# A change to a kernel

A Trainium2 kernel in raw Bass. Each change is traced through the code before it is run; then its result is given, and at the end why.

## The inputs

From the reference program:

~~~python
kernel_name = 'mk_adj_resnorm_d4_adj_r2_60d617'
~~~

The reference program's inputs, by name, type and shape:

~~~text
x: float32 [4096, 256]
adj: float32 [4096, 4096]
L0_gnn_W1: float32 [512, 256]
L0_gnn_b1: float32 [256]
L0_gnn_W2: float32 [512, 256]
L0_gnn_b2: float32 [256]
L1_gnn_W: float32 [8, 256, 32]
L1_gnn_b: float32 [8, 32]
L2_gnn_W1: float32 [128, 256]
L2_gnn_b1: float32 [128]
L2_gnn_W2: float32 [256, 128]
L2_gnn_b2: float32 [256]
L3_gnn_W: float32 [256, 256]
L3_gnn_b: float32 [256]
~~~

## The kernel

This version passes the check below. Parts that the changes do not touch are left out, as marked.

~~~python
from contextlib import ExitStack
import concourse.bass as bass
from concourse import mybir
F32 = mybir.dt.float32
F16 = mybir.dt.float16
F8 = mybir.dt.float8e4
U32 = mybir.dt.uint32
U8 = mybir.dt.uint8
BF16 = mybir.dt.bfloat16
I32 = mybir.dt.int32
ALU = mybir.AluOpType
ACT = mybir.ActivationFunctionType
AXX = mybir.AxisListType.X
P = 128
N = 4096
D = 256
TILES = N // P
GROUP = 512
GROUPS = N // GROUP
GT = GROUP // P
CT = 4
CHUNKS = TILES // CT
CW = CT * GROUP
GD = GT * D
KD = D // P
RAW = 4
CUT = 2
A_UP = 4096.0
F_UP = 256.0
W_UP = 1024.0
DOWN = 1.0 / (F_UP * W_UP)
LN_EPS = 1e-5
DEG_EPS = 1e-8
PAIR = 2
LOADS = CHUNKS // PAIR
CONV1, CONV2, HEADS, NORM, LAST = range(5)
LAYERS = 5
def gnn_kernel(nc, x, xT, adjT, diag, diagT, w1, w2, wh, w2a, w2b, w3, b1, b2, bh, b2a, b2b, b3, out):
# ... lines 39 to 41 left out
    with ExitStack() as ctx:
        def sb(name, shape, dt):
            return ctx.enter_context(nc.sbuf_tensor(name, shape, dt))
        def ps(name, shape):
            return ctx.enter_context(nc.psum_tensor(name, shape, F32))
        def sem(name):
            return ctx.enter_context(nc.semaphore(name))
# ... lines 49 to 58 left out
        agg = sb("agg", [P, KD, GROUP], F32)
# ... lines 60 to 71 left out
        odd_ones = sb("odd_ones", [P, 2], F32)
        odd_sum = sb("odd_sum", [P, 1], F32)
        one_value = sb("one_value", [1, 1], I32)
        w1_s = sb("w1_s", [P, 2, 2 * KD, D], F16)
        w2_s = sb("w2_s", [P, 2, 2 * KD, D], F16)
# ... lines 77 to 117 left out
        masks = nc.dram_tensor("masks", (GROUPS, LOADS, P, PAIR, CW), U8, kind="Internal").ap()
# ... lines 119 to 122 left out
        weights_set = sem("weights_set")
# ... lines 124 to 132 left out
        odd_summed = sem("odd_summed")
        one_value_set = sem("one_value_set")
        left = sem("left")
        class Signals:
            def __init__(self, way):
# ... lines 138 to 144 left out
                self.half0_done = sem(f"{way}_half0_done")
                self.half_out = [sem(f"{way}_half0_out"), sem(f"{way}_half1_out")]
                self.fhi_set = sem(f"{way}_fhi_set")
                self.flo_set = sem(f"{way}_flo_set")
# ... lines 149 to 191 left out
        def tail_of(l, g):
            if is_first(g):
                return l - 1, GROUPS - 1
            return l, g - 1
        def is_first(g):
            return isinstance(g, int) and g == 0
        def free(eng, semaphore, count):
            if not is_first(count):
                eng.wait_ge(semaphore, count)
        def steady(eng, *values):
            held = [v if isinstance(v, int) else eng.snap(eng.to_reg(v)) for v in values]
            eng.wait_ge(consts_set, 1)
            return held
        def rows(t, g):
            return t[:, bass.ds(g * GT, GT)]
        def layer(eng, s, l, group):
            group(s, l, 0)
            group(s, l, 1)
            with eng.Fori(2, GROUPS) as g:
                group(s, l, g)
        def run(eng, group, last, decided, again):
            layer(eng, by_mask, CONV1, group)
            decided()
            eng.wait_ge(one_value_set, 1)
            flag = eng.value_load(one_value[0:1, 0:1], min_val=0, max_val=1)
            with eng.If(flag == 1):
                for l in range(CONV2, LAYERS):
                    layer(eng, by_mask, l, group)
                last(by_mask, LAST, GROUPS - 1)
            with eng.Else():
                eng.drain()
                eng.nop().then_inc(left, 1)
                eng.wait_ge(left, 5)
                again()
                for l in range(LAYERS):
                    layer(eng, by_parts, l, group)
                last(by_parts, LAST, GROUPS - 1)
        def nothing():
            pass
        def summed(s, l, g, c):
            if l == CONV2:
                return s.col_step, g * (CHUNKS + 1) + c + 1
            if l == HEADS and c < CHUNKS - 1:
                return s.col_step, GROUPS * (CHUNKS + 1) + g * (TILES - 1) + (c + 1) * CT
            if l == HEADS:
                return s.col_set, GROUPS + g + 1
            return s.chunk_used, 0
        block = ctx.enter_context(nc.Block())
        @block.gpsimd
        def _(pool):
# ... lines 242 to 249 left out
            nc.gpsimd.affine_select(out=ident_up[:], in_=ident_up[:], compare_op=ALU.not_equal, fill=A_UP,
                                    base=0, pattern=[[-1, P]], channel_multiplier=1).then_inc(consts_set, 1)
            pool.wait_ge(one_value_set, 1)
            flag = pool.value_load(one_value[0:1, 0:1], min_val=0, max_val=1)
            with pool.If(flag == 0):
                pool.drain()
# ... lines 256 to 258 left out
            def load_raw(s, l, g, c):
                k = (l * GROUPS + g) * CHUNKS + c
                if s is by_mask and not (is_first(g) and c < RAW):
                    sp.wait_ge(mask_made, k - RAW + 1)
                    sp.wait_ge(equal_counted, k - RAW + 1)
                if s is by_parts and not (l == 0 and is_first(g) and c < RAW):
                    read, count = summed(s, l, g, c - RAW) if c >= RAW else summed(s, *tail_of(l, g), c + CHUNKS - RAW)
                    done, count, g = steady(sp, k - RAW + 1, count, g)
                    sp.wait_ge(s.hi_cut, done)
                    sp.wait_ge(s.lo_cut, done)
                    free(sp, read, count)
                sp.dma_start(raw[:, c % RAW, :], adjT[g, c]).then_inc(s.raw_in[c % RAW], 16)
            def store_mask(g, c):
                made, g = steady(sp, g * CHUNKS + c + 1, g)
                sp.wait_ge(mask_made, made)
                sp.dma_start(masks[g, c // PAIR, :, c % PAIR, :], mask_made_ring[:, c % RAW, :].bitcast(U8)).then_inc(
                    mask_out[c % RAW], 16)
            def load_mask(s, l, g, q):
                tl, tg = tail_of(l, g)
                if tl >= CONV2:
                    read, count = summed(s, tl, tg, (q + 1) * PAIR - 1)
                    used, count, g = steady(sp, (tl * GROUPS + tg) * CHUNKS + (q + 1) * PAIR, count, g)
                    sp.wait_ge(s.chunk_used, used)
                    free(sp, read, count)
                sp.dma_start(mask_in_ring[:, q].bitcast(U8), masks[g, q]).then_inc(mask_in[q], 16)
            def load_side(s, g):
                free(sp, s.side_lo_set, g)
                sp.dma_start(w[:].rearrange("p a b -> p (a b)").rearrange("p (k n) -> p k n", k=KD),
                             xT_t[g]).then_inc(s.side_in, 16)
            def load_x_again(s, g):
                if is_first(g):
                    sp.wait_ge(s.side_lo_set, GROUPS)
                else:
                    sp.wait_ge(s.v_set, GROUPS + g)
                sp.dma_start(x_in[:], x_t[g]).then_inc(s.x_again_in, 16)
            def store(s, g):
                sp.wait_ge(s.out_set, g + 1)
                sp.dma_start(out_t[g], u[:]).then_inc(s.out_written, 16)
            def tail(s, tl, tg, c):
                if tl == CONV1 and c == 0:
                    load_side(s, tg)
                if tl == CONV2 and c == 0:
                    load_x_again(s, tg)
                if tl == LAST and c == 5:
                    store(s, tg)
# ... lines 304 to 331 left out
            def last(s, tl, tg):
                for c in range(CHUNKS):
                    tail(s, tl, tg, c)
                sp.wait_ge(s.out_written, 16 * GROUPS)
            def decided():
                for c in range(CHUNKS - 3, CHUNKS):
                    store_mask(GROUPS - 1, c)
                sp.wait_ge(equal_counted, GROUPS * CHUNKS)
                for i in range(RAW):
                    sp.wait_ge(mask_out[i], 16 * (CHUNKS // RAW))
                for q in range(LOADS):
                    load_mask(by_mask, CONV2, 0, q)
                for i in range(RAW):
                    sp.wait_ge(mask_out[i], 16 * GROUPS * (CHUNKS // RAW))
            def again():
                for q in range(LOADS):
                    sp.wait_ge(mask_in[q], 16)
            run(sp, group, last, decided, again)
        WEIGHTS = 16 * 12
        @block.tensor
        def _(pe):
            def products(s, l, g, c, ready, count, terms):
# ... lines 354 to 358 left out
                for h in range(2):
                    if c == 0 and not (l == CONV1 and is_first(g)):
                        if h == 1:
                            steady(pe)
                        pe.wait_ge(s.half_out[h], emptied)
                    for t in range(CT):
                        m = c * CT + t
# ... lines 366 to 383 left out
            def own_features(g, j, o, start, stop):
                for n, part in enumerate((f_hi, f_lo)):
                    own = part[:, NORM % 2, bass.ds(g * GT + j, 1), 0:P].rearrange("p a b -> p (a b)")
                    last = nc.tensor.matmul(o, own, ident_up[:], start=start and n == 0, stop=stop and n == 1)
                return last
            def stream(s, l, g, c):
                k = (l * GROUPS + g) * CHUNKS + c
                def parts_ready(count):
                    pe.wait_ge(s.hi_cut, count)
                    pe.wait_ge(s.lo_cut, count)
                def made_ready(count):
                    pe.wait_ge(mask_made, count)
                def mask_ready(count):
                    pe.wait_ge(mask_in[c // PAIR], count)
                if s is by_parts:
                    upper, lower = a_hi[:, c % CUT, :], a_lo[:, c % CUT, :]
                    products(s, l, g, c, parts_ready, k + 1, [(f_hi, upper), (f_hi, lower), (f_lo, upper)])
                elif l == CONV1:
                    mask = mask_made_ring[:, c % RAW, :]
                    products(s, l, g, c, made_ready, k + 1, [(f_hi, mask), (f_lo, mask)])
                else:
                    mask = mask_in_ring[:, c // PAIR, c % PAIR, :]
                    products(s, l, g, c, mask_ready, 16 * ((l - CONV2) * GROUPS + g + 1), [(f_hi, mask), (f_lo, mask)])
            def turn_own(s, tg):
                pe.wait_ge(s.side_lo_set, 3 * GROUPS)
                free(pe, s.own_out, tg)
                for j in range(GT):
                    last = own_features(tg, j, p_turn[:, 0, j * P:(j + 1) * P], start=True, stop=True)
                last.then_inc(s.own_turned, 1)
            def turn_hidden(s, tg):
                if is_first(tg):
                    pe.wait_ge(consts_set, 3)
                pe.wait_ge(s.side_lo_set, GROUPS + tg)
                for h in range(KD):
                    for j in range(GT):
                        for part in (f_hi, f_lo):
                            own = part[:, 1, bass.ds(tg * GT + j, 1), h * P:(h + 1) * P].rearrange("p a b -> p (a b)")
                            last = nc.tensor.matmul(p_turn[:, h, j * P:(j + 1) * P], own, ident_up[:],
                                                    start=part is f_hi, stop=part is f_lo)
                last.then_inc(s.turned, 1)
            def turn_new(s, tg):
                pe.wait_ge(s.x_new, GROUPS + tg + 1)
                pe.wait_ge(s.side_lo_set, 2 * GROUPS + tg)
                for h in range(KD):
                    for j in range(GT):
                        last = nc.tensor.transpose(p_turn[:, h, j * P:(j + 1) * P], u[:, j, h * P:(h + 1) * P], ident[:])
                last.then_inc(s.turned, 1)
            def times(o, rows_hi, rows_lo, weights, start, stop):
                nc.tensor.matmul(o, rows_hi, weights[0], start=start, stop=False)
                nc.tensor.matmul(o, rows_hi, weights[1], start=False, stop=False)
                return nc.tensor.matmul(o, rows_lo, weights[0], start=False, stop=stop)
            def product(s, tl, tg):
                n = tl * GROUPS + tg
                pe.wait_ge(s.agg_lo_set, n + 1)
                free(pe, s.v_set, n)
                if tl == CONV1:
                    pe.wait_ge(weights_set, len(staged))
                if tl in (CONV1, CONV2):
                    pe.wait_ge(s.side_lo_set, n + 1)
                weights = {CONV1: w1_s, CONV2: w2_s, HEADS: wh_s, NORM: w2b_s, LAST: w3_s}[tl]
                parts = [(agg_hi, agg_lo, k) for k in range(1 if tl == NORM else KD)]
                if tl in (CONV1, CONV2):
                    parts = [(side_hi, side_lo, k) for k in range(KD)] + parts
                for j in range(GT):
                    at = slice(j * P, (j + 1) * P)
                    for i, (hi, lo, k) in enumerate(parts):
                        last = times(p_y[:, j, :], hi[:, k, at], lo[:, k, at], (weights[:, 0, i], weights[:, 1, i]),
                                     start=(i == 0), stop=(i == len(parts) - 1))
                last.then_inc(s.y_done, 1)
            def hidden(s, tg):
                pe.wait_ge(s.side_lo_set, 2 * GROUPS + tg + 1)
                free(pe, s.w_part, tg)
                for j in range(GT):
                    at = slice(j * P, (j + 1) * P)
                    for k in range(KD):
                        last = times(p_h[:, j, :], side_hi[:, k, at], side_lo[:, k, at], (w2a_s[:, 0, k], w2a_s[:, 1, k]),
                                     start=(k == 0), stop=(k == KD - 1))
                last.then_inc(s.h_done, 1)
            def columns(s, tl, tg):
                n = (tl - CONV2) * GROUPS + tg
                pe.wait_ge(s.col_set, n + 1)
                if is_first(n):
                    pe.wait_ge(consts_set, 1)
                free(pe, s.deg_set, tg if tl == CONV2 else GROUPS)
                if tl == HEADS:
                    free(pe, s.adj_r_set, tg)
                for j in range(GT):
                    last = nc.tensor.matmul(p_col[:, j:j + 1], col[:, j * P:(j + 1) * P], ones[:], start=True, stop=True)
                last.then_inc(s.col_done, 1)
            def tail(s, tl, tg, c):
                if tl in (CONV2, HEADS) and c == 0:
                    columns(s, tl, tg)
                if tl == CONV2 and c == 0:
                    turn_hidden(s, tg)
                if tl == NORM and s is by_mask and c == 0:
                    turn_own(s, tg)
                if tl >= 0 and c == (3 if tl == NORM else 2):
                    product(s, tl, tg)
                if tl == HEADS and c == 5:
                    turn_new(s, tg)
                if tl == HEADS and c == 6:
                    hidden(s, tg)
            def group(s, l, g):
                for c in range(CHUNKS):
                    stream(s, l, g, c)
                    tail(s, *tail_of(l, g), c)
            def last(s, tl, tg):
                for c in range(CHUNKS):
                    tail(s, tl, tg, c)
            def decided():
                pe.wait_ge(odd_counted, 1)
                nc.tensor.matmul(p_h[0:1, 0, 0:2], ones[:], odd_ones[:], start=True, stop=True).then_inc(odd_summed, 1)
            run(pe, group, last, decided, nothing)
        @block.scalar
        def _(act):
            def first_features(s, c):
                act.wait_ge(s.x_piece_in[c], 16)
                nc.scalar.activation(f_hi[:, 0, c * GT:(c + 1) * GT, :], xs[:, c * GT:(c + 1) * GT, :], ACT.Copy,
                                     scale=F_UP).then_inc(s.fhi_set, 1)
            def stream(s, l, g, c):
                k = (l * GROUPS + g) * CHUNKS + c
                came = 16 * ((l * GROUPS + g) * (CHUNKS // RAW) + c // RAW + 1)
                if s is by_parts:
                    act.wait_ge(s.raw_in[c % RAW], came)
                    if not (l == 0 and is_first(g) and c < CUT):
                        act.wait_ge(s.chunk_used, k - CUT + 1)
                    nc.scalar.activation(a_hi[:, c % CUT, :], raw[:, c % RAW, :], ACT.Copy, scale=A_UP).then_inc(s.hi_cut, 1)
                elif l == CONV1:
                    came, used, written, read = steady(act, came, k - RAW + 1, 16 * (g * (CHUNKS // RAW) + c // RAW), g)
                    act.wait_ge(s.raw_in[c % RAW], came)
                    if not (is_first(g) and c < RAW):
                        act.wait_ge(s.chunk_used, used)
                        act.wait_ge(mask_out[c % RAW], written)
                    if c == 0:
                        free(act, surplus_added, read)
                    nc.scalar.activation(mask_made_ring[:, c % RAW, :], raw[:, c % RAW, :].bitcast(U32), ACT.Sign,
                                         saturate=False, accum_out=counts[:, 0, c:c + 1]).then_inc(mask_made, 1)
            def cut_weights():
                act.wait_ge(weights_in, WEIGHTS)
                for stage, cut_into in staged:
                    nc.scalar.activation(cut_into[:, 0].rearrange("p k n -> p (k n)"), stage, ACT.Copy,
                                         scale=W_UP).then_inc(weights_hi_set, 1)
            def tail(s, tl, tg, c):
                if tl < 0:
                    return
                n = tl * GROUPS + tg
                wide = D if tl == NORM else GROUP
                if c == 0:
                    act.wait_ge(s.half0_done, n + 1)
                    if tl == CONV1 and is_first(tg):
                        act.wait_ge(weights_set, len(staged))
                    free(act, s.agg_lo_set, n)
                    nc.scalar.activation(agg[:, 0, 0:wide], main[0][:, 0:wide], ACT.Copy,
                                         scale=1.0 if s is by_mask else 1.0 / A_UP).then_inc(s.half_out[0], 1)
                    if s is by_mask:
                        act.wait_ge(s.chunk_used, CHUNKS * (n + 1))
                        second = agg[:, 0, D:2 * D] if tl == NORM else agg[:, 1, :]
                        nc.scalar.activation(second, main[1][:, 0:wide], ACT.Copy).then_inc(s.half_out[1], 1)
                    if tl == NORM and s is by_mask:
                        act.wait_ge(s.own_turned, tg + 1)
                        act.wait_ge(s.h_done, GROUPS)
                        act.wait_ge(s.agg_set, n)
                        nc.scalar.activation(side[:, 0, :], p_turn[:, 0, :], ACT.Copy, scale=1.0 / A_UP).then_inc(s.own_out, 1)
                if c == 1:
                    if tl == CONV1:
                        act.wait_ge(s.side_in, 16 * (tg + 1))
                        if is_first(tg):
                            act.wait_ge(weights_set, len(staged))
                        free(act, s.y_done, n)
                        nc.scalar.activation(side_hi.rearrange("p k n -> p (k n)"), w[:].rearrange("p a b -> p (a b)"),
                                             ACT.Copy, scale=F_UP).then_inc(s.side_hi_set, 1)
                    if tl == CONV2:
                        act.wait_ge(s.turned, tg + 1)
                        act.wait_ge(s.y_done, n)
                        nc.scalar.activation(side_hi, p_turn[:], ACT.Copy, scale=1.0 / A_UP).then_inc(s.side_hi_set, 1)
                    if s is by_mask:
                        act.wait_ge(s.agg_set, n + 1)
                    else:
                        act.wait_ge(s.half_out[1], n + 1)
                    free(act, s.y_done, n)
                    if tl == NORM:
                        nc.scalar.activation(agg_hi[:, 0, :], agg[:, 0, :], ACT.Copy).then_inc(s.agg_hi_set, 1)
                    else:
                        nc.scalar.activation(agg_hi[:], agg[:], ACT.Copy).then_inc(s.agg_hi_set, 1)
                if tl == CONV1 and c == 3:
                    act.wait_ge(s.v_set, n + 1)
                    nc.scalar.activation(rows(xs, tg), v[:], ACT.Relu).then_inc(s.relu_set, 1)
                    nc.scalar.activation(f_hi[:, 1, bass.ds(tg * GT, GT), :], v[:], ACT.Relu, scale=F_UP).then_inc(s.fhi_set, 1)
                if tl == CONV2 and c == 2:
                    act.wait_ge(s.root_in, tg + 1)
                    nc.scalar.activation(root[:], sums[:], ACT.Sqrt, bias=zero[:]).then_inc(s.root_set, 1)
                if tl >= CONV2 and c == (4 if tl == NORM else 3):
                    act.wait_ge(s.mv_set, (tl - CONV2) * GROUPS + tg + 1)
                    nc.scalar.activation(std[:], mv[:, :, 1:2].rearrange("p a b -> p (a b)"), ACT.Sqrt,
                                         bias=ln_eps[:]).then_inc(s.std_set, 1)
                if tl == CONV2 and c == 4:
                    act.wait_ge(s.x_new, tg + 1)
                    nc.scalar.activation(f_hi[:, 0, bass.ds(tg * GT, GT), :], rows(xs, tg), ACT.Copy,
                                         scale=F_UP).then_inc(s.fhi_set, 1)
                if tl == HEADS and c == 4:
                    act.wait_ge(s.x_new, GROUPS + tg + 1)
                    nc.scalar.activation(rows(xs, tg), u[:], ACT.Copy).then_inc(s.x_kept, 1)
                if tl == HEADS and c == 5:
                    act.wait_ge(s.turned, GROUPS + tg + 1)
                    act.wait_ge(s.y_done, 2 * GROUPS)
                    free(act, s.h_done, tg)
                    nc.scalar.activation(side_hi, p_turn[:], ACT.Copy, scale=F_UP).then_inc(s.side_hi_set, 1)
                if tl in (HEADS, NORM) and c == (6 if tl == HEADS else 5):
                    act.wait_ge(s.w_set, (tl - HEADS) * GROUPS + tg + 1)
                    wide = P if tl == HEADS else D
                    nc.scalar.activation(f_hi[:, (tl + 1) % 2, bass.ds(tg * GT, GT), 0:wide], w[:, :, 0:wide], ACT.Copy,
                                         scale=F_UP).then_inc(s.fhi_set, 1)
            def group(s, l, g):
                if l == CONV1 and is_first(g):
                    act.wait_ge(consts_set, 1)
                for c in range(CHUNKS):
                    if l == CONV1 and is_first(g):
                        first_features(s, c)
                    stream(s, l, g, c)
                    if s is by_mask and l == CONV1 and is_first(g) and c == CHUNKS - 1:
                        cut_weights()
                    tail(s, *tail_of(l, g), c)
            def last(s, tl, tg):
                for c in range(CHUNKS):
                    tail(s, tl, tg, c)
            run(act, group, last, nothing, nothing)
        @block.vector
        def _(dve):
            def cut_low(dst, src, upper, up):
                return nc.vector.scalar_tensor_tensor(out=dst, in0=src, scalar=up, in1=upper,
                                                      op0=ALU.mult, op1=ALU.subtract)
            def first_features(s, c):
                at = slice(c * GT, (c + 1) * GT)
                dve.wait_ge(s.x_piece_in[c], 16)
                dve.wait_ge(s.fhi_set, c + 1)
                cut_low(f_lo[:, 0, at, :].rearrange("p a b -> p (a b)"), xs[:, at, :].rearrange("p a b -> p (a b)"),
                        f_hi[:, 0, at, :].rearrange("p a b -> p (a b)"), F_UP).then_inc(s.flo_set, 1)
            def stream(s, l, g, c):
                k = (l * GROUPS + g) * CHUNKS + c
                came = 0
                if s is by_parts:
                    chunk = raw[:, c % RAW, :]
                    dve.wait_ge(s.raw_in[c % RAW], 16 * ((l * GROUPS + g) * (CHUNKS // RAW) + c // RAW + 1))
                    dve.wait_ge(s.hi_cut, k + 1)
                    if not (l == 0 and is_first(g) and c < CUT):
                        dve.wait_ge(s.chunk_used, k - CUT + 1)
                    cut_low(a_lo[:, c % CUT, :], chunk, a_hi[:, c % CUT, :], A_UP).then_inc(s.lo_cut, 1)
                elif l == CONV1:
                    chunk = raw[:, c % RAW, :].rearrange("p (t n) -> p t n", t=CT)
                    values = value_cols[:, bass.ds(g * GROUP, GROUP)].unsqueeze(1).to_broadcast([P, CT, GROUP])
                    scrap = colw[:, 0:CW // 2].bitcast(BF16).rearrange("p (t n) -> p t n", t=CT)
                    dve.wait_ge(s.raw_in[c % RAW], 16 * (g * (CHUNKS // RAW) + c // RAW + 1))
                    free(dve, equal_counted, k)
                    if c == 0:
                        free(dve, surplus_added, g)
                    nc.vector.scalar_tensor_tensor(out=scrap, in0=chunk, scalar=1.0, in1=values, op0=ALU.mult,
                                                   op1=ALU.is_equal,
                                                   accum_out=counts[:, 1, c:c + 1],
                                                   ).then_inc(equal_counted, 1)
                    if c == CHUNKS - 1:
                        dve.wait_ge(equal_counted, k + 1)
                        dve.wait_ge(mask_made, k + 1)
                        if is_first(g):
                            nc.vector.tensor_tensor(surplus[:], counts[:, 0, :], counts[:, 1, :], ALU.subtract).then_inc(surplus_added, 1)
                        else:
                            nc.vector.tensor_tensor(counts[:, 0, :], counts[:, 0, :], counts[:, 1, :], ALU.subtract).then_inc(surplus_found, 1)
                            dve.wait_ge(surplus_found, g)
                            nc.vector.tensor_tensor(surplus[:], surplus[:], counts[:, 0, :], ALU.add).then_inc(surplus_added, 1)
                else:
                    chunk = mask_in_ring[:, c // PAIR, c % PAIR, :]
                    came = 16 * ((l - CONV2) * GROUPS + g + 1)
                if l == CONV2:
                    n = g * (CHUNKS + 1)
                    if c == 0:
                        came, read = steady(dve, came, g) if s is by_mask else (came, g)
                        if s is by_mask:
                            dve.wait_ge(mask_in[c // PAIR], came)
                        free(dve, s.col_set, read)
                        nc.vector.tensor_copy(colw[:], chunk).then_inc(s.col_step, 1)
                    else:
                        came, before = steady(dve, came, n + c) if s is by_mask else (came, n + c)
                        if s is by_mask:
                            dve.wait_ge(mask_in[c // PAIR], came)
                        dve.wait_ge(s.col_step, before)
                        nc.vector.tensor_tensor(colw[:], colw[:], chunk, ALU.add).then_inc(s.col_step, 1)
                    if c == CHUNKS - 1:
                        dve.wait_ge(s.col_step, n + CHUNKS)
                        nc.vector.tensor_tensor(colw[:, 0:2 * GROUP], colw[:, 0:2 * GROUP], colw[:, 2 * GROUP:],
                                                ALU.add).then_inc(s.col_step, 1)
                        dve.wait_ge(s.col_step, n + CHUNKS + 1)
                        free(dve, s.col_done, g)
                        nc.vector.tensor_tensor(col[:], colw[:, 0:GROUP], colw[:, GROUP:2 * GROUP],
                                                ALU.add).then_inc(s.col_set, 1)
                if l == HEADS:
                    n = GROUPS * (CHUNKS + 1) + g * (TILES - 1)
                    dve.wait_ge(s.r_set, c + 1 if is_first(g) else GROUPS)
                    for t in range(CT):
                        m = c * CT + t
                        part = chunk[:, t * GROUP:(t + 1) * GROUP]
                        r = r_norm[:, m:m + 1]
                        came, before, read = steady(dve, came, n + m, GROUPS + g) if s is by_mask else (came, n + m, GROUPS + g)
                        if s is by_mask and t == 0:
                            dve.wait_ge(mask_in[c // PAIR], came)
                        if m == 0:
                            dve.wait_ge(s.col_set, read)
                            nc.vector.tensor_scalar(colw[:, 0:GROUP], part, r, None, ALU.mult).then_inc(s.col_step, 1)
                        elif m < TILES - 1:
                            dve.wait_ge(s.col_step, before)
                            nc.vector.scalar_tensor_tensor(out=colw[:, 0:GROUP], in0=part, scalar=r, in1=colw[:, 0:GROUP],
                                                           op0=ALU.mult, op1=ALU.add).then_inc(s.col_step, 1)
                        else:
                            dve.wait_ge(s.col_step, before)
                            dve.wait_ge(s.col_done, read)
                            nc.vector.scalar_tensor_tensor(out=col[:], in0=part, scalar=r, in1=colw[:, 0:GROUP],
                                                           op0=ALU.mult, op1=ALU.add).then_inc(s.col_set, 1)
            def bias(t):
                return t[:].unsqueeze(1).to_broadcast([P, GT, t.shape[1]])
            def inverse_root(dst, value, eps, guess, scrap, step, n, done):
                nc.vector.scalar_tensor_tensor(out=scrap, in0=value, scalar=eps, in1=guess, op0=ALU.add,
                                               op1=ALU.mult).then_inc(step, 1)
                dve.wait_ge(step, 2 * n + 1)
                nc.vector.scalar_tensor_tensor(out=scrap, in0=scrap, scalar=-0.5, in1=guess, op0=ALU.mult,
                                               op1=ALU.mult).then_inc(step, 1)
                dve.wait_ge(step, 2 * n + 2)
                nc.vector.scalar_tensor_tensor(out=dst, in0=scrap, scalar=1.5, in1=guess, op0=ALU.add,
                                               op1=ALU.mult).then_inc(done, 1)
            def norm(s, tl, tg, dst):
                n = (tl - CONV2) * GROUPS + tg
                dve.wait_ge(s.v_set, tl * GROUPS + tg + 1)
                for j in range(GT):
                    last = nc.vector.bn_stats(stats[:, j, :], v[:, j, :])
                last.then_inc(s.stats_set, 1)
                now, = steady(dve, n + 1)
                dve.wait_ge(s.stats_set, now)
                for j in range(GT):
                    last = nc.vector.bn_aggr(mv[:, j, :], stats[:, j, :])
                last.then_inc(s.mv_set, 1)
                dve.wait_ge(s.std_set, n + 1)
                nc.vector.reciprocal(guess[:], std[:]).then_inc(s.guess_set, 1)
                dve.wait_ge(s.guess_set, n + 1)
                inverse_root(rstd[:].unsqueeze(2), mv[:, :, 1:2], LN_EPS, guess[:].unsqueeze(2), scrap[:].unsqueeze(2),
                             s.newton, n, s.rstd_set)
                dve.wait_ge(s.rstd_set, n + 1)
                for j in range(GT):
# ... lines 728 to 730 left out
            def cut_w(s, tl, tg):
                wide = P if tl == HEADS else D
                dve.wait_ge(s.fhi_set, (tl + 1) * GROUPS + tg + 1)
                nc.vector.scalar_tensor_tensor(out=f_lo[:, (tl + 1) % 2, bass.ds(tg * GT, GT), 0:wide],
                                               in0=w[:, :, 0:wide], scalar=F_UP,
                                               in1=f_hi[:, (tl + 1) % 2, bass.ds(tg * GT, GT), 0:wide],
                                               op0=ALU.mult, op1=ALU.subtract).then_inc(s.flo_set, 1)
            def cut_weights():
                for i, (stage, cut_into) in enumerate(staged):
                    dve.wait_ge(weights_hi_set, i + 1)
                    cut_low(cut_into[:, 1].rearrange("p k n -> p (k n)"), stage,
                            cut_into[:, 0].rearrange("p k n -> p (k n)"), W_UP).then_inc(weights_set, 1)
            def v_from_y(first):
                return nc.vector.scalar_tensor_tensor(out=v[:], in0=p_y[:], scalar=DOWN, in1=first, op0=ALU.mult, op1=ALU.add)
            def v_from_scaled_y(scale, tg):
                for j in range(GT):
                    last = nc.vector.scalar_tensor_tensor(out=v[:, j, :], in0=p_y[:, j, :], scalar=scale[:, bass.ds(tg * GT + j, 1)],
                                                          in1=v[:, j, :], op0=ALU.mult, op1=ALU.add)
                return last
            def tail(s, tl, tg, c):
# ... lines 751 to 754 left out
                if c == 0 and s is by_parts:
# ... lines 756 to 758 left out
                    second = agg[:, 0, D:2 * D] if tl == NORM else agg[:, 1, :]
                    nc.vector.tensor_scalar(second, main[1][:, 0:wide], 1.0 / A_UP, None, ALU.mult).then_inc(s.half_out[1], 1)
                if c == 0 and s is by_mask:
                    dve.wait_ge(s.half_out[0], n + 1)
                    dve.wait_ge(s.half_out[1], n + 1)
                    value = value_cols[:, bass.ds(tg * GROUP, GROUP)]
                    if tl == NORM:
                        nc.vector.tensor_tensor(agg[:, 0, :], agg[:, 0, :], value, ALU.mult).then_inc(s.agg_part, 1)
                        dve.wait_ge(s.agg_part, tg + 1)
                        dve.wait_ge(s.own_out, tg + 1)
                        nc.vector.tensor_tensor(agg[:, 0, :], agg[:, 0, :], side[:, 0, :], ALU.add).then_inc(s.agg_set, 1)
                    else:
                        nc.vector.tensor_tensor(agg[:], agg[:], value.unsqueeze(1).to_broadcast([P, KD, GROUP]),
                                                ALU.mult).then_inc(s.agg_set, 1)
                if c == 1:
                    if tl == CONV1:
                        dve.wait_ge(s.side_hi_set, n + 1)
                        cut_low(side_lo.rearrange("p k n -> p (k n)"), w[:].rearrange("p a b -> p (a b)"),
                                side_hi.rearrange("p k n -> p (k n)"), F_UP).then_inc(s.side_lo_set, 1)
                    if tl == CONV2:
                        dve.wait_ge(s.side_hi_set, n + 1)
                        cut_low(side_lo, p_turn[:], side_hi, 1.0 / A_UP).then_inc(s.side_lo_set, 1)
                    dve.wait_ge(s.agg_hi_set, n + 1)
                    if tl == NORM:
                        nc.vector.tensor_tensor(agg_lo[:, 0, :], agg[:, 0, :], agg_hi[:, 0, :], ALU.subtract).then_inc(s.agg_lo_set, 1)
                    else:
                        nc.vector.tensor_tensor(agg_lo[:], agg[:], agg_hi[:], ALU.subtract).then_inc(s.agg_lo_set, 1)
                if tl == CONV2 and c == 1:
                    dve.wait_ge(s.col_done, tg + 1)
                    if s is by_mask:
                        nc.vector.tensor_tensor(rows(deg, tg), p_col[:, 0:GT], rows(value_rows, tg), ALU.mult).then_inc(s.deg_set, 1)
                    else:
                        nc.vector.tensor_copy(rows(deg, tg), p_col[:, 0:GT]).then_inc(s.deg_set, 1)
                    dve.wait_ge(s.deg_set, tg + 1)
                    free(dve, s.r_set, tg)
                    nc.vector.tensor_scalar(none[:], rows(deg, tg), 1.0, 0.0, ALU.add, ALU.is_equal).then_inc(s.none_set, 1)
                    nc.vector.tensor_scalar(sums[:, 1, :], rows(deg, tg), DEG_EPS, None, ALU.add)
                    dve.wait_ge(s.none_set, 2 * tg + 1)
                    nc.vector.scalar_tensor_tensor(out=sums[:, 0, :], in0=rows(deg, tg), scalar=1.0, in1=none[:],
                                                   op0=ALU.add, op1=ALU.add).then_inc(s.root_in, 1)
                if tl == CONV2 and c == 2:
                    dve.wait_ge(s.root_set, tg + 1)
                    nc.vector.reciprocal(root[:], root[:]).then_inc(s.recip_set, 1)
                    nc.vector.tensor_scalar(none[:], none[:], -1.0, 1.0, ALU.mult, ALU.add).then_inc(s.none_set, 1)
                    dve.wait_ge(s.recip_set, tg + 1)
                    inverse_root(root[:], sums[:], 0.0, root[:], root_scrap[:], s.root_newton, tg, s.root_exact)
                    dve.wait_ge(s.none_set, 2 * tg + 2)
                    dve.wait_ge(s.root_exact, tg + 1)
                    nc.vector.tensor_copy(rows(r_last, tg), root[:, 1, :])
                    nc.vector.tensor_scalar(rows(r_last_down, tg), root[:, 1, :], DOWN, None, ALU.mult)
                    nc.vector.scalar_tensor_tensor(out=rows(r_norm_down, tg), in0=root[:, 0, :], scalar=DOWN, in1=none[:],
                                                   op0=ALU.mult, op1=ALU.mult)
                    nc.vector.tensor_tensor(rows(r_norm, tg), root[:, 0, :], none[:], ALU.mult).then_inc(s.r_set, 1)
                if tl == HEADS and c == 1:
                    dve.wait_ge(s.col_done, GROUPS + tg + 1)
                    if s is by_mask:
                        nc.vector.tensor_tensor(rows(adj_r, tg), p_col[:, 0:GT], rows(value_rows, tg), ALU.mult).then_inc(s.adj_r_set, 1)
                    else:
                        nc.vector.tensor_copy(rows(adj_r, tg), p_col[:, 0:GT]).then_inc(s.adj_r_set, 1)
                if tl == CONV1 and c == 3:
                    dve.wait_ge(s.y_done, n + 1)
                    free(dve, s.fhi_set, GROUPS + tg)
                    free(dve, s.relu_set, tg)
                    v_from_y(bias(b1_s)).then_inc(s.v_set, 1)
                    dve.wait_ge(s.relu_set, tg + 1)
                    dve.wait_ge(s.fhi_set, GROUPS + tg + 1)
                    cut_low(f_lo[:, 1, at, :], xs[:, at, :], f_hi[:, 1, at, :], F_UP).then_inc(s.flo_set, 1)
                if tl == CONV2 and c == 3:
                    dve.wait_ge(s.y_done, n + 1)
                    v_from_y(bias(b2_s)).then_inc(s.y_read, 1)
                    dve.wait_ge(s.y_read, tg + 1)
                    nc.vector.scalar_tensor_tensor(out=v[:], in0=v[:], scalar=0.0, in1=rows(xs, tg), op0=ALU.max,
                                                   op1=ALU.add).then_inc(s.v_part, 1)
                    dve.wait_ge(s.v_part, tg + 1)
                    dve.wait_ge(s.x_again_in, 16 * (tg + 1))
                    nc.vector.scalar_tensor_tensor(out=v[:], in0=v[:], scalar=0.0, in1=x_in[:], op0=ALU.max,
                                                   op1=ALU.add).then_inc(s.v_set, 1)
                    norm(s, tl, tg, lambda j: xs[:, bass.ds(tg * GT + j, 1), :].rearrange("p a b -> p (a b)")).then_inc(s.x_new, 1)
                if tl == CONV2 and c == 4:
                    dve.wait_ge(s.fhi_set, 2 * GROUPS + tg + 1)
                    cut_low(f_lo[:, 0, at, :], xs[:, at, :], f_hi[:, 0, at, :], F_UP).then_inc(s.flo_set, 1)
                if tl == HEADS and c == 2:
                    dve.wait_ge(s.x_new, GROUPS + tg)
                    nc.vector.tensor_tensor(v[:], rows(xs, tg), bias(bh_s), ALU.add).then_inc(s.pre_set, 1)
                if tl == HEADS and c == 3:
                    dve.wait_ge(s.y_done, n + 1)
                    dve.wait_ge(s.pre_set, tg + 1)
                    v_from_y(v[:]).then_inc(s.v_set, 1)
                    free(dve, s.turned, GROUPS + tg)
                    free(dve, s.x_kept, tg)
                    norm(s, tl, tg, lambda j: u[:, j, :]).then_inc(s.x_new, 1)
                if tl == HEADS and c == 5:
                    dve.wait_ge(s.side_hi_set, 2 * GROUPS + tg + 1)
                    cut_low(side_lo, p_turn[:], side_hi, F_UP).then_inc(s.side_lo_set, 1)
                if tl == HEADS and c == 6:
                    dve.wait_ge(s.h_done, tg + 1)
                    dve.wait_ge(s.fhi_set, 3 * GROUPS + tg)
                    dve.wait_ge(s.flo_set, 3 * GROUPS + tg)
                    nc.vector.scalar_tensor_tensor(out=w[:, :, 0:P], in0=p_h[:], scalar=DOWN, in1=bias(b2a_s),
                                                   op0=ALU.mult, op1=ALU.add).then_inc(s.w_part, 1)
                    dve.wait_ge(s.w_part, tg + 1)
                    nc.vector.tensor_tensor(w[:, :, 0:P], w[:, :, 0:P],
                                            rows(r_norm, tg).unsqueeze(2).to_broadcast([P, GT, P]),
                                            ALU.mult).then_inc(s.w_set, 1)
                    cut_w(s, tl, tg)
                if tl == NORM and c == 2:
                    nc.vector.tensor_tensor(none[:], rows(adj_r, tg), rows(r_norm, tg), ALU.add).then_inc(s.extra_set, 1)
                    dve.wait_ge(s.extra_set, 2 * tg + 1)
                    nc.vector.tensor_tensor(none[:], none[:], rows(r_norm, tg), ALU.mult).then_inc(s.extra_set, 1)
                    dve.wait_ge(s.extra_set, 2 * tg + 2)
                    dve.wait_ge(s.x_new, 2 * GROUPS + tg)
                    for j in range(GT):
                        last = nc.vector.scalar_tensor_tensor(out=v[:, j, :], in0=b2b_s[:], scalar=none[:, j:j + 1],
                                                              in1=xs[:, bass.ds(tg * GT + j, 1), :].rearrange("p a b -> p (a b)"),
                                                              op0=ALU.mult, op1=ALU.add)
                    last.then_inc(s.pre_set, 1)
                if tl == NORM and c == 4:
                    dve.wait_ge(s.y_done, n + 1)
                    dve.wait_ge(s.pre_set, GROUPS + tg + 1)
                    v_from_scaled_y(r_norm_down, tg).then_inc(s.v_set, 1)
                    norm(s, tl, tg, lambda j: xs[:, bass.ds(tg * GT + j, 1), :].rearrange("p a b -> p (a b)")).then_inc(s.x_new, 1)
                    dve.wait_ge(s.x_new, 2 * GROUPS + tg + 1)
                    dve.wait_ge(s.fhi_set, 4 * GROUPS + tg)
                    dve.wait_ge(s.flo_set, 4 * GROUPS + tg)
                    nc.vector.tensor_tensor(w[:], rows(xs, tg), rows(r_last, tg).unsqueeze(2).to_broadcast([P, GT, D]),
                                            ALU.mult).then_inc(s.w_set, 1)
                if tl == NORM and c == 5:
                    dve.wait_ge(s.w_set, GROUPS + tg + 1)
                    cut_w(s, tl, tg)
                if tl == LAST and c == 2:
                    dve.wait_ge(s.x_new, 3 * GROUPS)
                    free(dve, s.out_set, tg)
                    nc.vector.tensor_tensor(v[:], rows(xs, tg), bias(b3_s), ALU.add).then_inc(s.pre_set, 1)
                if tl == LAST and c == 3:
                    dve.wait_ge(s.y_done, n + 1)
                    dve.wait_ge(s.pre_set, 2 * GROUPS + tg + 1)
                    v_from_scaled_y(r_last_down, tg).then_inc(s.v_set, 1)
                    dve.wait_ge(s.x_kept, GROUPS)
                    free(dve, s.out_written, 16 * tg)
                    norm(s, tl, tg, lambda j: u[:, j, :]).then_inc(s.out_set, 1)
            def group(s, l, g):
                for c in range(CHUNKS):
                    if l == CONV1 and is_first(g):
                        first_features(s, c)
                    if s is by_mask and l == CONV1 and c == 0:
                        if is_first(g):
                            dve.wait_ge(values_in, 16)
                        else:
                            dve.wait_ge(values_in, 48)
                    stream(s, l, g, c)
                    if s is by_mask and l == CONV1 and is_first(g) and c == CHUNKS - 1:
                        cut_weights()
                    tail(s, *tail_of(l, g), c)
            def last(s, tl, tg):
                for c in range(CHUNKS):
                    tail(s, tl, tg, c)
            def decided():
                dve.wait_ge(surplus_added, GROUPS)
                nc.vector.tensor_scalar(zero_rows[:], value_rows[:], 0.0, None, ALU.is_equal).then_inc(odd_step, 1)
                dve.wait_ge(odd_step, 1)
                nc.vector.tensor_reduce(odd_ones[:, 0:1], surplus[:], AXX, ALU.add)
                nc.vector.tensor_reduce(odd_ones[:, 1:2], zero_rows[:], AXX, ALU.add).then_inc(odd_counted, 1)
                dve.wait_ge(odd_summed, 1)
                nc.vector.tensor_reduce(odd_sum[0:1, :], p_h[0:1, 0, 0:2], AXX, ALU.add).then_inc(odd_step, 1)
                dve.wait_ge(odd_step, 2)
                nc.vector.tensor_scalar(one_value[:], odd_sum[0:1, :], 0.0, None, ALU.is_equal).then_inc(one_value_set, 1)
            run(dve, group, last, decided, nothing)
_INS = ["x", "xT", "adjT", "diag", "diagT", "w1", "w2", "wh", "w2a", "w2b", "w3", "b1", "b2", "bh", "b2a", "b2b", "b3"]
def kernel(x, adj, L0_gnn_W1, L0_gnn_b1, L0_gnn_W2, L0_gnn_b2, L1_gnn_W, L1_gnn_b, L2_gnn_W1, L2_gnn_b1,
           L2_gnn_W2, L2_gnn_b2, L3_gnn_W, L3_gnn_b):
    import numpy as np
    import concourse.bacc as bacc
    from concourse.bass_utils import run_bass_kernel_spmd
    x, adj = np.asarray(x), np.asarray(adj)
    heads = np.asarray(L1_gnn_W)
    data = {
        "x": x,
        "xT": x.T,
        "adjT": adj.reshape(GROUPS, GROUP, CHUNKS, CT, P).transpose(0, 2, 4, 3, 1).reshape(GROUPS, CHUNKS, P, CW),
        "diag": np.diagonal(adj),
        "diagT": np.diagonal(adj).reshape(TILES, P).T,
        "w1": np.asarray(L0_gnn_W1),
        "w2": np.asarray(L0_gnn_W2),
        "wh": heads.transpose(1, 0, 2).reshape(D, D),
        "w2a": np.asarray(L2_gnn_W1).T,
        "w2b": np.asarray(L2_gnn_W2).T,
        "w3": np.asarray(L3_gnn_W).T,
        "b1": np.asarray(L0_gnn_b1),
        "b2": np.asarray(L0_gnn_b2),
        "bh": np.asarray(L1_gnn_b).reshape(D),
        "b2a": np.asarray(L2_gnn_b1),
        "b2b": np.asarray(L2_gnn_b2),
        "b3": np.asarray(L3_gnn_b),
    }
    nc = bacc.Bacc("TRN2", target_bir_lowering=False, num_devices=1)
    arrays, args = {}, []
    for name in _INS:
        a = np.ascontiguousarray(data[name])
        arrays[f"in_{name}"] = a
        args.append(nc.dram_tensor(f"in_{name}", a.shape, mybir.dt.from_np(a.dtype), kind="ExternalInput").ap())
    args.append(nc.dram_tensor("out", (N, D), F32, kind="ExternalOutput").ap())
    gnn_kernel(nc, *args)
    r = run_bass_kernel_spmd(nc, [arrays], core_ids=[0])
    return r.results[0]["out"]
~~~

## The check

Each version is built for the chip and then run in the instruction-level simulator with its race detector on. The run must end, and the outputs must be finite and agree with the reference within bounds. A version can fail by a data race, a semaphore race, a deadlock, NaN or inf, wrong values, a read of memory that it has not written, or a refusal by the build. The simulator fills memory that was never written with NaN and refuses most reads of bytes that still belong to an earlier tile. The race detector takes semaphore waits and drains, with what follows from them, as order. Queue order serves between TensorE's matmuls and transposes, except in the row-tile case below; on another engine it does not order a compute instruction's write after an earlier compute instruction's read, whatever the distance. It also counts as data races, when nothing orders them, two engines on one PSUM bank and 32-partition quadrant, reads included; two matmuls from different row tiles of one tiling mode into one bank and quadrant; and two Pool instructions in which different Q7 cores both read or both write the same 16 partitions, the cores being counted from each operand's start partition. A wait on an engine's compute instruction covers its earlier compute instructions. Most reads of SBUF or PSUM bytes last written under another tensor's name are refused, padding included.

## Change 1, to the kernel above

~~~diff
--- before.py
+++ after.py
@@ -921,7 +921,7 @@
                 dve.wait_ge(odd_summed, 1)
                 nc.vector.tensor_reduce(odd_sum[0:1, :], p_h[0:1, 0, 0:2], AXX, ALU.add).then_inc(odd_step, 1)
                 dve.wait_ge(odd_step, 2)
-                nc.vector.tensor_scalar(one_value[:], odd_sum[0:1, :], 0.0, None, ALU.is_equal).then_inc(one_value_set, 1)
+                nc.vector.tensor_scalar(one_value[:], odd_sum[0:1, :], -1.0, None, ALU.is_equal).then_inc(one_value_set, 1)
             run(dve, group, last, decided, nothing)
 _INS = ["x", "xT", "adjT", "diag", "diagT", "w1", "w2", "wh", "w2a", "w2b", "w3", "b1", "b2", "bh", "b2a", "b2b", "b3"]
 def kernel(x, adj, L0_gnn_W1, L0_gnn_b1, L0_gnn_W2, L0_gnn_b2, L1_gnn_W, L1_gnn_b, L2_gnn_W1, L2_gnn_b1,
~~~

### Trace

1. The single hunk is in the Vector engine's `decided()`: the immediate compared with `odd_sum[0:1, :]` goes from `0.0` to `-1.0`. It touches the value in `one_value`, hence `flag` in `run` and in the GpSimd block. Operands, shapes and `one_value_set` are unchanged.

2. Can `odd_sum` equal -1? It adds `p_h[0:1, 0, 0:2]`, the matmul of `ones` with `odd_ones`. Column 1 counts zeros of `value_rows`, so it is at least 0. Column 0 sums `surplus`, that is `counts[:, 0, :]` (Sign of the raw bits as U32: nonzero entries) minus `counts[:, 1, :]` (entries equal to the row's value). For a row with a nonzero value, equal entries are nonzero entries, so the surplus is at least 0. A zero value subtracts that row's zeros and adds 1 in column 1, so exactly -1 takes a coincidence. `flag` becomes 0 and every engine that calls `run` takes `eng.Else()`.

3. Which branch did the original take? The inputs come from `setup_inputs`, whose values are not printed. If `odd_sum` was nonzero, the original already ran `by_parts` and nothing changes. If it was 0, the branch is newly exercised and needs a trace.

4. The barrier: `eng.drain()`, `eng.nop().then_inc(left, 1)`, `eng.wait_ge(left, 5)`. Four engines call `run`; the fifth increment belongs to GpSimd under `pool.If(flag == 0)`, where `pool.drain()` is printed and the rest is left out. Deciding lines in `__init__`, the SP `group`, `products`, `norm` and the head of the Vector `tail` are also left out.

5. Are `by_mask` DMAs in flight at the barrier? SP's `decided` waits `equal_counted` 64 and `mask_out[i]` 16·8·2 = 256, all stores. `again()` waits `mask_in[q]` 16 for the four `load_mask` calls. `load_side` for groups 0..6 was consumed through `side_in` 16·(tg+1); group 7's tail has not run. The raw loads were all consumed by `stream`. `Signals` names its semaphores per way, so the counts restart from 0.

6. Ring `raw`, slot c % 4. k=0..3 load freely. k=4 waits `hi_cut`, `lo_cut` 1. `summed` gives `(chunk_used, 0)` in CONV1, which `free` skips. CONV2, g=0, c=4: `col_step` 0·9+0+1 = 1, the `tensor_copy` of chunk 0. g=1, c=0 asks for chunk 4 of g=0: 5. g=1, c=3 asks for chunk 7: 8, its add. HEADS, g=0, c=4: 72+4 = 76, after m=0..3. Chunk 7 uses `col_set` 8+g+1, the m=31 instruction. Every Vector reader of a slot is covered before the reload.

7. Ring `a_hi`/`a_lo`, slot c % 2. ScalarE and VectorE both wait `chunk_used` k−1, the products of chunk k−2. ScalarE's overwrite of `a_hi` follows `cut_low` of k−2, because TensorE waited `lo_cut` before those products. `raw_in` counts: k=0 needs 16, k=4 needs 32, k=319 (l=4, g=7, c=7) needs 16·(39·2+2) = 1280, the 80th load of slot 3.

8. Shared one-off semaphores. `weights_set` reached `len(staged)` in `cut_weights` during `by_mask` CONV1 group 0, so the waits in `product` and ScalarE's `tail` are met at once. `consts_set` only grows. `values_in` waits sit under `s is by_mask`.

9. Is `xs` stale? The `by_mask` tails wrote ReLU rows for groups 0..6 into `xs`. `first_features(s, c)` waits `s.x_piece_in[c]` 16, a per-way semaphore, which only a fresh load on this way can raise. That load lies in the omitted SP `group`; the printed waits order the read after it.

10. `agg` without `agg_set`. ScalarE writes `agg[:, 0, ...]` (`half_out[0]`), then at c=1 waits `half_out[1]` n+1, before reading `agg`. Is its own write ordered? VectorE's waits before `second` are in lines 756 to 758, left out. A printed chain exists for l·8+g ≥ 1: TensorE waits `half_out[0]` at c=0 of the next group. ScalarE's `stream` waits `chunk_used` k−1 at c=1, which covers only chunk 7 of the previous group, so that chain does not close it. This read rests on the unprinted lines.

11. Scales. Products carry A_UP·F_UP; both halves are multiplied by 1/A_UP, leaving F_UP, and `DOWN` removes F_UP·W_UP. `deg` and `adj_r` are plain copies of `p_col`, since the raw chunks already hold the values. `turn_own` is `by_mask` only; `own_features` takes `start`/`stop`, and any `by_parts` use is in omitted `products`.

12. Weighing. The change forces a branch the kernel provides for general adjacency, and the printed counts, ring waits and scales of that branch are consistent. No fault is certain. The riskiest newly run access is the reload of `raw` against the Vector column sums, closed by `free(sp, read, count)` with `sp.wait_ge(s.lo_cut, done)`. The `agg` read and the fifth `left` increment stay open in omitted lines; a race or hang there is the residual risk. The forecast is a pass.

Verdict before the run: it passes the check (chance of passing: 85 in 100).

### Result

The version failed with a data race.

~~~text
RaceCondition: Single-core race (core 0)
READ(agg) without proper synchronization with prior op WRITE(agg) which is Activation instruction #138, but this READ is only synchronized with Activation instructions through #137.
Prior Instruction I-10880 : ACT Activation wait:S[weights_set]>=6 out=[dt.float32@agg_set:[[1024, 128], [1, 512]]] in=[dt.float32@main0_set:[[512, 128], [1, 512]], 0, 0.000244140625, 0] func=ActivationFunctionType.Copy  update:S[parts_half0_out]++1
Current Instruction I-10888 : ACT Activation wait:S[parts_half1_out]>=1 out=[dt.float16@agg_hi_set:[[1024, 128], [1, 1024]]] in=[dt.float32@agg_set:[[1024, 128], [1, 1024]], 0, 1, 0] func=ActivationFunctionType.Copy  update:S[parts_agg_hi_set]++1
~~~

## Trying a fix

Step 10 names this read: I-10888 waits `parts_half1_out` 1, a VectorE count, while ScalarE's own write #138 (I-10880) raises `parts_half0_out` and its wait covers only #137. The `by_parts` arm needs ScalarE to wait `half_out[0]` as well; the same line serves every layer, NORM included.

~~~diff
--- before.py
+++ after.py
@@ -560,4 +560,5 @@
                         act.wait_ge(s.agg_set, n + 1)
                     else:
+                        act.wait_ge(s.half_out[0], n + 1)
                         act.wait_ge(s.half_out[1], n + 1)
                     free(act, s.y_done, n)
~~~

ScalarE raises `half_out[0]` once per tail at c=0, so n + 1 at c=1 names exactly the write of this tail and was raised by an earlier instruction: no deadlock. VectorE's later read of `agg` is ordered through `agg_hi_set`. The remaining risk is a second fault in `by_parts`, newly reached by the changed flag, perhaps in a left-out line; the printed ring waits and counts show none. Chance of passing: 82 in 100.

The patched version passed the check.

The run confirms that the added wait orders the read of `agg` and that no second fault shows in `by_parts`; the patched version was not run on a chip. The patch cures the fault and keeps all of change 1. It adds no order beyond what the read needs. A VectorE wait on `half_out[0]` before it writes `second` would also serve, but would order that write after ScalarE's too, which nothing printed asks for.

## Why change 1 failed

The rule comes from the check and the message: only semaphore waits and drains, with what follows from them, order ScalarE instructions; queue order does not.

These lines stand in the passing kernel, which most likely took `by_mask` (branch not printed). There the read waits `agg_set`, which VectorE raises after waiting on both halves.

Harm on a chip is unsettled (not run). The Trainium skill, "VectorE: DVE Perf Modes", warns that a same-engine read-after-write is not safe without a semaphore, and says that one intervening op removed the staleness measured on VectorE. At the reported pair two activations intervene, the cut in `stream` and the write of `side_hi`; in `last`, for the tail of LAST, none does.

The trace in hindsight. Step 10 reached the exact pair and showed that the `chunk_used` chain does not order it (k = 9 waits for 8, group 0's chunks only). It then ended: "This read rests on the unprinted lines." Those three lines could not be judged, but step 12 went wrong in the weighing: "No fault is certain", with the `raw` reload named as riskiest and a pass forecast. That assumed an unseen VectorE wait on `half_out[0]`.

The printed code showed no order for the pair. `by_mask` has `dve.wait_ge(s.half_out[0], n + 1)` before `agg_set`; the `else` arm waits `half_out[1]` alone. `free(act, s.y_done, n)` is skipped at n = 0 and later covers only the previous group's product. Judged on the printed lines alone, a data race was the forecast to make; the message now shows that lines 756 to 758 hold no wait that covers the write.

Step 3 left the original branch open; the race in the first `by_parts` tail indicates `by_mask`. The patched version passes, so the `left` barrier that steps 4 and 12 left open does not hang in the simulator. The counts in steps 5 to 7 (256, 5, 8, 76, 1280) recount correctly.

To carry over. When a change forces a branch that the passing run may never have taken, treat that branch as untested, and compare its waits with the other branch's for each buffer. A ScalarE or VectorE read of the same engine's earlier write needs a drain or a wait that covers that write, whether on its own increment, on that of a later compute instruction of the engine, or through another engine that waited for it; if nothing printed does, forecast the race and name the left-out lines that could change the verdict.
